# A change to a kernel

A Trainium2 kernel in raw Bass. Each change is traced through the code before it is run; then its result is given, and at the end why.

## The inputs

From the reference program:

~~~python
kernel_name = 'mk_hybrid_d1_jaxref_r4_156df9'
~~~

The reference program's inputs, by name, type and shape:

~~~text
L0_attn_a_x: float32 [2, 2048, 256]
L0_attn_a_Wq: float32 [16, 256, 16]
L0_attn_a_Wk: float32 [16, 256, 16]
L0_attn_a_Wv: float32 [16, 256, 16]
L0_attn_b_in_proj_w: float32 [8, 1024, 256]
L0_attn_b_conv_w: float32 [8, 512, 1, 4]
L0_attn_b_conv_b: float32 [8, 512]
L0_attn_b_out_proj_w: float32 [8, 256, 512]
L0_attn_b_router_w1: float32 [128, 256]
L0_attn_b_router_w2: float32 [8, 128]
L0_ffn_weight: float32 [256, 256]
~~~

## The kernel

This version passes the check below. Parts that the changes do not touch are left out, as marked.

~~~python
from contextlib import ExitStack
import numpy as np
import concourse.bass as bass
from concourse import mybir
F32 = mybir.dt.float32
F32R = mybir.dt.float32r
BF16 = mybir.dt.bfloat16
ALU = mybir.AluOpType
ACT = mybir.ActivationFunctionType
AX = mybir.AxisListType
P = 128
BATCH, SEQ, EMB = 2, 2048, 256
TOK = BATCH * SEQ
TILES = TOK // P
SBLK = TOK // 512
KC = EMB // P
HEADS, DH = 16, 16
# ... lines 18 to 23 left out
EPS = 1e-5
# ... lines 25 to 31 left out
def steps(eng, n):
    yield 0
    with eng.Fori(1, n) as i:
        yield i
def first(i):
    return isinstance(i, int) and i == 0
class Chain:
    def __init__(self, eng, sem, base=0):
        self.eng, self.sem, self.base, self.n = eng, sem, base, 0
    def __call__(self, ins):
# ... lines 42 to 203 stand in the diff
    for kb, (b, q) in enumerate(blocks):
        units = 4 * (q + 1)
        nb, nq = blocks[(kb + 1) % len(blocks)]
        maxes = [("max", nb, nq, qt, pair, ch) for qt in range(4) for pair in range(GRP // 2) for ch in range(nq + 1)]
        slots = GRP * units
        done = 0
        for u in range(units):
            for h in range(GRP):
# ... lines 212 to 224 left out
def phase_attention(nc, env, qk_parts, max_rows):
    with ExitStack() as ctx:
        def sb(name, shape, dt=F32):
            return ctx.enter_context(nc.sbuf_tensor("at_" + name, shape, dt))
        sem = env["sem"]
        ident, identb, mask_q, mask_k = env["ident"], env["identb"], env["mask_q"], env["mask_k"]
        res, v_all = env["res"], env["v_all"]
# ... lines 232 to 259 left out
        o_copied, turned, turn_chain = sem("at_o_copied"), sem("at_turned"), sem("at_turn_chain")
# ... lines 261 to 263 left out
        with nc.Block() as block:
            @block.sync
            def _(sp):
# ... lines 267 to 284 left out
            def _(pool):
                for b in range(BATCH):
                    pool.memset(vb[b][:, :, :, DH:], 1.0).then_inc(v_ones, 1)
                for g in steps(pool, NGRP):
                    for b in range(BATCH):
                        if not first(g):
                            pool.wait_ge(valued, item_end(b, g))
                        for t in range(KTILES):
                            ins = pool.tensor_copy(vb[b][:, t, :, 0:DH], v_all[:, b * KTILES + t, bass.ts(g, GRP), :])
                        ins.then_inc(v_copied[b], 1)
            @block.tensor
            def _(pe):
# ... lines 297 to 323 left out
                with pe.Fori(0, NGRP) as g:
                    s = m = v = n_lift = n_turn = 0
                    for step in order:
# ... lines 327 to 364 left out
                        else:
# ... lines 366 to 369 left out
                            ins.then_inc(turned, 1)
                            n_turn += 1
            @block.scalar
            def _(act):
                with act.Fori(0, NGRP) as g:
                    s = v = n = 0
                    for kind, b, q, u, h in [o for o in order if o[0] in ("score", "value")]:
# ... lines 377 to 385 left out
                        else:
                            v += 1
                            if u == 4 * q + 3:
                                act.wait_ge(valued, g * n_value + v)
                                if n:
                                    act.wait_ge(turned, g * n_block + n)
                                act.activation(o_t[:], ps_o[:], ACT.Copy).then_inc(o_copied, 1)
                                n += 1
            @block.vector
            def _(dve):
                def max_step(step, m, base):
                    _, b, q, qt, pair, ch = step
# ... lines 398 to 401 left out
                def lift(b, q, count, chain_base, max_base):
# ... lines 403 to 408 left out
                    dve.tensor_tensor(nm3[:, :, 2], nm_r[:], nm3[:, :, 1], ALU.subtract).then_inc(nm_ready, 1)
# ... lines 410 to 417 left out
                with dve.Fori(0, NGRP) as g:
                    m = n_lift = n_turn = 0
                    for step in order:
# ... lines 421 to 428 left out
                        elif kind == "turn":
                            dve.wait_ge(turned, g * n_block + n_turn + 1)
# ... lines 431 to 437 left out
                            link(dve.tensor_tensor(r, r, gain[:].rearrange("p t h d -> p t (h d)"), ALU.add))
                            n_turn += 1
def transposed_block(res, s):
    return res[:, bass.ts(s, 4), :].rearrange("p t d -> p (t d)").rearrange("p (c q) -> p c q", c=KC)
def phase_ffn(nc, env, name, w_t, untranspose, out=None):
    with ExitStack() as ctx:
        def sb(n, shape, dt=F32):
            return ctx.enter_context(nc.sbuf_tensor(f"{name}_{n}", shape, dt))
        def ps(n, shape):
# ... lines 447 to 472 stand in the diff
                sp.dma_start(w_raw[:], w_t.rearrange("(c p) n -> p c n", p=P)).then_inc(loaded, 16)
# ... lines 474 to 496 stand in the diff
                link(dve.tensor_scalar(nhalf[:], scale[:], -0.5, None, ALU.mult))
# ... lines 498 to 525 stand in the diff
                    for s in range(SBLK):
                        if s:
                            pe.wait_ge(joined, s)
                        for t in range(4):
                            for c in range(KC):
# ... lines 531 to 556 stand in the diff
            return ctx.enter_context(nc.sbuf_tensor("rt_" + n, shape, dt))
        def ps(n, shape):
            return ctx.enter_context(nc.psum_tensor("rt_" + n, shape, F32))
# ... lines 560 to 572 stand in the diff
        cand = sb("cand", [P, TILES, EXPERTS])
        pick1 = sb("pick1", [P, TILES, EXPERTS])
# ... lines 575 to 592 stand in the diff
                sp.dma_start(w1_raw[:], w1_t.rearrange("(c p) n -> p c n", p=P)).then_inc(loaded, 16)
                sp.dma_start(w2[:], w2_t).then_inc(loaded, 16)
                sp.wait_ge(comb_copied, 1)
                for half in range(2):
                    dst = comb_t[half * 16:(half + 1) * 16].rearrange("a e t -> (a e) t")
                    sp.dma_start(dst, comb_tt[:, half]).then_inc(stored, 16)
                sp.wait_ge(stored, 32)
            @block.gpsimd
# ... lines 601 to 638 stand in the diff
                def pick(out, top):
                    link(dve.tensor_reduce(top[:], lg[:], AX.X, ALU.max))
                    link(dve.tensor_tensor(out[:], lg[:], wide(top), ALU.not_equal))
                    link(dve.scalar_tensor_tensor(out=out[:], in0=out[:], scalar=float(EXPERTS), in1=idx[:],
                                                  op0=ALU.mult, op1=ALU.add))
                    link(dve.tensor_reduce(m2[:], out[:], AX.X, ALU.min))
                    link(dve.tensor_tensor(out[:], out[:], wide(m2), ALU.is_equal))
                link(dve.tensor_copy(lg[:], ps_l[:]))
                link(dve.tensor_reduce(m1[:], lg[:], AX.X, ALU.max))
                dve.tensor_tensor(cand[:], lg[:], wide(m1), ALU.subtract).then_inc(shifted, 1)
                dve.wait_ge(shifted, 1)
                pick(pick1, m1)
                link(dve.scalar_tensor_tensor(out=lg[:], in0=pick1[:], scalar=NEG, in1=lg[:],
                                              op0=ALU.mult, op1=ALU.add))
                pick(pick2, m1)
                link(dve.tensor_tensor(pick1[:], pick1[:], pick2[:], ALU.add))
                dve.wait_ge(exp_done, 1)
                link(dve.tensor_tensor(ex[:], ex[:], pick1[:], ALU.mult))
                link(dve.tensor_reduce(m1[:], ex[:], AX.X, ALU.add))
                link(dve.reciprocal(m2[:], m1[:]))
# ... lines 659 to 707 stand in the diff
            return ctx.enter_context(nc.sbuf_tensor("mx_" + n, shape, dt))
        def ps(n, shape):
            return ctx.enter_context(nc.psum_tensor("mx_" + n, shape, F32))
        def sem(n):
            return env["sem"]("mx_" + n)
        res, ht_hi, ht_lo = env["res"], env["ht_hi"], env["ht_lo"]
        WIN, WOUT = KC * 2 * INNER, CCH * EMB
# ... lines 715 to 717 left out
        w_raw = sb("w_raw", [P, WIN + WOUT])
        w_hi = sb("w_hi", [P, 2, WIN + WOUT], F32R)
        w_lo = sb("w_lo", [P, 2, WIN + WOUT], F32R)
# ... lines 721 to 730 left out
        part = sb("part", [P, KC, 512])
# ... lines 732 to 740 left out
        w_hi_done, w_lo_done, hist_zero = sem("w_hi"), sem("w_lo"), sem("hist_zero")
        x_made, z_made, o_made = sem("x_made"), sem("z_made"), sem("o_made")
        x_copied, gated, silu_done, hi_done = sem("x_copied"), sem("gated"), sem("silu"), sem("hi")
        tap, mul_done, lo_done = sem("tap"), sem("mul"), sem("lo")
        hist_done, weighted, added = sem("hist"), sem("weighted"), sem("added")
# ... lines 746 to 754 left out
        with nc.Block() as block:
            @block.sync
            def _(sp):
                sp.dma_start(cw[:], conv_w).then_inc(c_loaded, 16)
                sp.dma_start(cb[:], conv_b).then_inc(c_loaded, 16)
                sp.dma_start(keep[:], keep_hist).then_inc(c_loaded, 16)
                def load_weights(e):
                    sp.dma_start(w_raw[:, 0:WIN].rearrange("p (c n) -> p c n", c=KC),
                                 win_t[bass.ds(e, 1)].rearrange("a (c p) n -> p (a c) n", p=P)).then_inc(w_loaded, 16)
                    sp.dma_start(w_raw[:, WIN:].rearrange("p (c n) -> p c n", c=CCH),
                                 wout_t[bass.ds(e, 1)].rearrange("a (c p) n -> p (a c) n", p=P)).then_inc(w_loaded, 16)
                def turn(pair, last):
                    for par, e, s, j, n, prev in walk(sp, pair):
                        if isinstance(s, int) and s == 0:
                            sp.wait_ge(w_lo_done, (e + 1) * CCH)
                            load_weights(EXPERTS - 1 if last and par else e + 1)
                        sp.wait_ge(weighted, n + 1)
                        src = comb_t[bass.ds(s * 4, 4), bass.ds(e, 1), :].rearrange("a e t -> e a t")
                        sp.dma_start(comb[:, j].rearrange("p (a t) -> p a t", a=4), src.to_broadcast([P, 4, P]))\
                          .then_inc(comb_loaded[j], 16)
                load_weights(0)
                with sp.Fori(0, EXPERTS // 2 - 1) as pair:
                    turn(pair, False)
                turn(EXPERTS // 2 - 1, True)
            @block.tensor
            def _(pe):
                pe.sem_inc(o_made, ACT_BUFS)
                def gated_in(par, e, s, j, n, c):
# ... lines 783 to 786 left out
                    for out, made, freed, col in ((ps_x, x_made, x_copied, INNER), (ps_z, z_made, gated, 0)):
                        pe.wait_ge(freed, k + 1)
                        i = 0
                        for kc in range(KC):
                            hi, lo = (w_in(w, par, kc, col + c * P) for w in (w_hi, w_lo))
# ... lines 792 to 920 left out
                def low(n, c):
                    k = n * CCH + c
                    pool.wait_ge(hi_done, k + 1)
                    pool.tensor_tensor(act_lo[:, c], act_x[:, c % 2], act_hi[:, c].bitcast(F32), ALU.subtract)\
                        .then_inc(lo_done, 1)
# ... lines 926 to 949 left out
def transformer(nc, x, wq_t, wk_t, wv_t, win_t, conv_w, conv_b, wout_t, w1_t, w2_t, wf_t,
                identity, identity_b, mask_q, mask_k, max_rows, ones, keep_hist, out):
    qk_parts = nc.dram_tensor("qk_parts", [2, 3, EMB, TOK], BF16, kind="Internal").ap()
    comb_t = nc.dram_tensor("comb_t", [TILES, EXPERTS, P], F32, kind="Internal").ap()
    with ExitStack() as ctx:
        def keep(name, shape, dt=F32):
            return ctx.enter_context(nc.sbuf_tensor("sb_" + name, shape, dt))
        env = {"sem": lambda name: ctx.enter_context(nc.semaphore(name))}
        consts = {"ident": (identity, F32, P), "ones": (ones, F32, P), "identb": (identity_b, BF16, P),
                  "mask_q": (mask_q, BF16, P), "mask_k": (mask_k, BF16, P)}
        for name, (_, dt, n) in consts.items():
            env[name] = keep(name, [P, n], dt)
        env["res"] = keep("res", [P, TILES, EMB])
        env["const_loaded"], env["const_dmas"] = env["sem"]("const_loaded"), len(consts)
        with nc.Block() as block:
            @block.sync
            def _(sp):
                for name, (src, _, _) in consts.items():
                    sp.dma_start(env[name][:], src).then_inc(env["const_loaded"], 16)
                sp.wait_ge(env["const_loaded"], len(consts) * 16)
        with ExitStack() as attention:
            env["v_all"] = attention.enter_context(nc.sbuf_tensor("v_all", [P, TILES, HEADS, DH], F32))
# ... lines 972 to 975 left out
            env["ht_hi"] = mixture.enter_context(nc.sbuf_tensor("ht_hi", [P, KC, TOK], F32R))
            env["ht_lo"] = mixture.enter_context(nc.sbuf_tensor("ht_lo", [P, KC, TOK], F32R))
# ... lines 978 to 1013 left out
~~~

## The check

Each version is built for the chip and then run in the instruction-level simulator with its race detector on. The run must end, and the outputs must be finite and agree with the reference within bounds. A version can fail by a data race, a semaphore race, a deadlock, NaN or inf, wrong values, a read of memory that it has not written, or a refusal by the build. The simulator fills memory that was never written with NaN and refuses most reads of bytes that still belong to an earlier tile.

## Change 1, to the kernel above

~~~diff
--- before.py
+++ after.py
@@ -42,162 +42,222 @@
         ins.then_inc(self.sem, 1)
         self.n += 1
         self.eng.wait_ge(self.sem, self.base + self.n)
-def layernorm_stats(dve, x, work, link, var_ready, sqrt_done, k):
-    stats, mean, ve, rstd, tmp = work["stats"], work["mean"], work["ve"], work["rstd"], work["tmp"]
-    with dve.Fori(0, TILES) as i:
-        dve.bn_stats(stats[:, i, :], x[:, i, :]).then_inc(work["stats_sem"], 1)
-    dve.wait_ge(work["stats_sem"], TILES * (k + 1))
-    even, odd = stats[:, :, 1], stats[:, :, 4]
-    link(dve.tensor_tensor(mean[:], even, odd, ALU.add))
-    link(dve.tensor_scalar(mean[:], mean[:], 0.5, None, ALU.mult))
-    link(dve.tensor_tensor(tmp[:], even, odd, ALU.subtract))
-    link(dve.scalar_tensor_tensor(out=tmp[:], in0=tmp[:], scalar=0.25, in1=tmp[:], op0=ALU.mult, op1=ALU.mult))
-    link(dve.tensor_tensor(ve[:], stats[:, :, 2], stats[:, :, 5], ALU.add))
-    link(dve.scalar_tensor_tensor(out=ve[:], in0=ve[:], scalar=1.0 / EMB, in1=tmp[:], op0=ALU.mult, op1=ALU.add))
-    link(dve.tensor_scalar(ve[:], ve[:], EPS, None, ALU.add))
-    dve.tensor_copy(rstd[:], ve[:]).then_inc(var_ready, 1)
-    dve.wait_ge(sqrt_done, k + 1)
-    link(dve.reciprocal(rstd[:], work["root"][:]))
-    link(dve.tensor_tensor(tmp[:], rstd[:], rstd[:], ALU.mult))
-    link(dve.tensor_tensor(tmp[:], tmp[:], ve[:], ALU.mult))
-    link(dve.tensor_scalar(tmp[:], tmp[:], -0.5, 1.5, ALU.mult, ALU.add))
-    link(dve.tensor_tensor(rstd[:], rstd[:], tmp[:], ALU.mult))
-def layernorm_root(act, work, var_ready, sqrt_done, k):
-    act.wait_ge(var_ready, k + 1)
-    act.activation(work["root"][:], work["rstd"][:], ACT.Sqrt).then_inc(sqrt_done, 1)
-def layernorm_buffers(sb, sem, name):
-    w = {"stats": sb(name + "_stats", [P, TILES, 6])}
-    for n in ("mean", "ve", "rstd", "tmp", "root"):
-        w[n] = sb(f"{name}_{n}", [P, TILES])
-    w["stats_sem"] = sem(name + "_stats_sem")
-    return w
+def pipeline(eng, step):
+    with eng.Fori(0, SBLK // 2 - 1) as h:
+        for j in range(2):
+            step(h * 2 + j, j, True, False)
+    step(SBLK - 2, 0, False, False)
+    step(SBLK - 1, 1, False, True)
+class Norm:
+    def __init__(self, env, name, sb, ps, used=None, per=1, outputs=None):
+        sem = env["sem"]
+        self.used, self.per = used, per
+        self.env, self.res, self.outputs = env, env["res"], outputs
+        self.stats = sb("stats", [P, 2, 4, 6])
+        self.mean, self.var, self.tmp = (sb(n, [P, 2, 4]) for n in ("mean", "var", "tmp"))
+        self.rstd, self.root, self.sq, self.scaled = (sb(n, [P, 2, 4]) for n in ("rstd", "root", "sq", "scaled"))
+        self.eps, self.nhalf, self.threehalf, self.power = (sb("n_" + n, [P, 4]) for n in ("eps", "nhalf", "threehalf", "power"))
+        self.xn = sb("xn", [P, 2, 4, EMB])
+        if outputs is None:
+            self.xt_hi = sb("xt_hi", [P, 2, KC, 512], F32R)
+            self.xt_lo = sb("xt_lo", [P, 2, KC, 512], F32R)
+        self.ps_t = ps("ps_t", [P, KC, 512])
+        for n in ("var_chain", "var_ready", "root_chain", "root_done", "normed", "transposed", "high_done",
+                  "low_done", "set"):
+            setattr(self, n + "_s", sem(f"{name}_{n}"))
+    def hi(self, i, j):
+        return self.xt_hi[:, j] if self.outputs is None else self.outputs[0][:, :, bass.ds(i * 512, 512)]
+    def lo(self, i, j):
+        return self.xt_lo[:, j] if self.outputs is None else self.outputs[1][:, :, bass.ds(i * 512, 512)]
+    def constants(self, pool):
+        for buf, value in ((self.eps, EPS), (self.nhalf, -0.5), (self.threehalf, 1.5), (self.power, -0.5)):
+            pool.memset(buf[:], value).then_inc(self.set_s, 1)
+        pool.wait_ge(self.set_s, 4)
+    def root_of(self, pool, i, j):
+        link = Chain(pool, self.root_chain_s, i * 6)
+        y, sq, sc = self.root[:, j], self.sq[:, j], self.scaled[:, j]
+        pool.wait_ge(self.var_ready_s, i + 1)
+        link(pool.tensor_tensor(sc, self.var[:, j], self.eps[:], ALU.add))
+        link(pool.tensor_tensor(y, sc, self.power[:], ALU.pow))
+        link(pool.tensor_tensor(sq, y, y, ALU.mult))
+        link(pool.tensor_tensor(sq, sq, sc, ALU.mult))
+        link(pool.tensor_tensor(sq, sq, self.nhalf[:], ALU.mult))
+        link(pool.tensor_tensor(sq, sq, self.threehalf[:], ALU.add))
+        pool.tensor_tensor(self.rstd[:, j], y, sq, ALU.mult).then_inc(self.root_done_s, 1)
+    def norm(self, dve, i, j):
+        link = Chain(dve, self.var_chain_s, i * 6)
+        st = self.stats[:, j]
+        for t in range(4):
+            ins = dve.bn_stats(st[:, t], self.res[:, i * 4 + t, :])
+        link(ins)
+        even, odd = st[:, :, 1], st[:, :, 4]
+        mean, var, tmp = self.mean[:, j], self.var[:, j], self.tmp[:, j]
+        link(dve.tensor_tensor(mean, even, odd, ALU.add))
+        link(dve.tensor_scalar(mean, mean, 0.5, None, ALU.mult))
+        link(dve.tensor_tensor(tmp, even, odd, ALU.subtract))
+        link(dve.scalar_tensor_tensor(out=tmp, in0=tmp, scalar=0.25, in1=tmp, op0=ALU.mult, op1=ALU.mult))
+        link(dve.tensor_tensor(var, st[:, :, 2], st[:, :, 5], ALU.add))
+        dve.scalar_tensor_tensor(out=var, in0=var, scalar=1.0 / EMB, in1=tmp, op0=ALU.mult, op1=ALU.add)\
+           .then_inc(self.var_ready_s, 1)
+    def apply(self, dve, i, j):
+        dve.wait_ge(self.root_done_s, i + 1)
+        dve.wait_ge(self.transposed_s, i + 1)
+        for t in range(4):
+            ins = dve.tensor_scalar(self.xn[:, j, t], self.res[:, i * 4 + t, :], self.mean[:, j, t:t + 1],
+                                    self.rstd[:, j, t:t + 1], ALU.subtract, ALU.mult)
+        ins.then_inc(self.normed_s, 1)
+    def turn(self, pe, i, j):
+        pe.wait_ge(self.normed_s, i + 1)
+        pe.wait_ge(self.low_done_s, i + 1)
+        for c in range(KC):
+            for t in range(4):
+                ins = pe.transpose(self.ps_t[:, c, t * P:(t + 1) * P], self.xn[:, j, t, c * P:(c + 1) * P],
+                                   self.env["ident"][:])
+        ins.then_inc(self.transposed_s, 1)
+    def high(self, act, i, j):
+        act.wait_ge(self.transposed_s, i + 1 + 2)
+        if self.used is not None:
+            act.wait_ge(self.used, (i + 1) * self.per)
+        act.activation(self.hi(i, j), self.ps_t[:], ACT.Copy).then_inc(self.high_done_s, 1)
+    def low(self, dve, i, j):
+        dve.wait_ge(self.high_done_s, i + 1)
+        dve.tensor_tensor(self.lo(i, j), self.ps_t[:], self.hi(i, j).bitcast(F32), ALU.subtract)\
+           .then_inc(self.low_done_s, 1)
+    def wait_parts(self, pe, i):
+        pe.wait_ge(self.low_done_s, i + 1 + 1)
 def phase_project(nc, env, x, wq_t, wk_t, wv_t, qk_parts):
     with ExitStack() as ctx:
         def sb(name, shape, dt=F32):
             return ctx.enter_context(nc.sbuf_tensor("pj_" + name, shape, dt))
-        sem = env["sem"]
-        ident = env["ident"]
+        def ps(name, shape):
+            return ctx.enter_context(nc.psum_tensor("pj_" + name, shape, F32))
+        def sem(name):
+            return env["sem"]("pj_" + name)
         res, v_all = env["res"], env["v_all"]
-        ln = layernorm_buffers(sb, sem, "ln1")
         w_raw = sb("w_raw", [P, 3, KC, EMB])
         w_hi = sb("w_hi", [P, 3, KC, EMB], F32R)
         w_lo = sb("w_lo", [P, 3, KC, EMB], F32R)
-        xn = sb("xn", [P, 4, EMB])
-        xt_hi = sb("xt_hi", [P, KC, 512], F32R)
-        xt_lo = sb("xt_lo", [P, KC, 512], F32R)
-        part = sb("part", [P, 4, 3, 512], BF16)
+        part = sb("part", [P, 2, 4, 3, 512], BF16)
         rest = sb("rest", [P, 4, 512])
-        ps_t = ctx.enter_context(nc.psum_tensor("pj_ps_t", [P, KC, 512], F32))
-        ps_p = ctx.enter_context(nc.psum_tensor("pj_ps_p", [P, 6, 512], F32))
-        loaded_x, loaded_w, loaded_c = sem("pj_loaded_x"), sem("pj_loaded_w"), env["const_loaded"]
-        var_ready, sqrt_done = sem("pj_var"), sem("pj_sqrt")
-        w_hi_done, w_lo_done = sem("pj_w_hi"), sem("pj_w_lo")
-        normed, transposed = sem("pj_normed"), sem("pj_transposed")
-        hi_done, lo_done, projected = sem("pj_hi"), sem("pj_lo"), sem("pj_projected")
-        first_done, rest_done, mid_done, low_done = sem("pj_first"), sem("pj_rest"), sem("pj_mid"), sem("pj_low")
-        v_done, stored, chain = sem("pj_v_done"), sem("pj_stored"), sem("pj_chain")
+        ps_p = ps("ps_p", [P, 6, 512])
+        loaded_x, loaded_w, loaded_c = sem("loaded_x"), sem("loaded_w"), env["const_loaded"]
+        w_hi_done, w_lo_done = sem("w_hi"), sem("w_lo")
+        projected, first_done, rest_done, mid_done, low_done = (
+            sem("projected"), sem("first"), sem("rest"), sem("mid"), sem("low"))
+        norm = Norm(env, "pj_n", sb, ps, projected, 6)
+        v_done, stored = sem("v_done"), [sem("stored0"), sem("stored1")]
         with nc.Block() as block:
             @block.sync
             def _(sp):
+                for j in range(2):
+                    sp.sem_inc(stored[j], 64)
                 xv = x.rearrange("b (n p) d -> p (b n) d", p=P)
-                sp.dma_start(res[:, 0:TILES // 2, :], xv[:, 0:TILES // 2, :]).then_inc(loaded_x, 16)
-                sp.dma_start(res[:, TILES // 2:, :], xv[:, TILES // 2:, :]).then_inc(loaded_x, 16)
-                for j, w in enumerate((wq_t, wk_t, wv_t)):
-                    sp.dma_start(w_raw[:, j], w.rearrange("(c p) n -> p c n", p=P)).then_inc(loaded_w, 16)
-                for s in steps(sp, SBLK):
+                for s in range(SBLK):
+                    sp.dma_start(res[:, 4 * s:4 * s + 4, :], xv[:, 4 * s:4 * s + 4, :]).then_inc(loaded_x, 16)
+                    if s < 3:
+                        w = (wq_t, wk_t, wv_t)[s]
+                        sp.dma_start(w_raw[:, s], w.rearrange("(c p) n -> p c n", p=P)).then_inc(loaded_w, 16)
+                def step(i, p, more, last):
                     for j in range(4):
-                        sp.wait_ge(first_done, s * 4 + j + 1)
-                        sp.wait_ge(mid_done, s * 4 + j + 1)
-                        sp.wait_ge(low_done, s * 4 + j + 1)
-                        dst = qk_parts[j // 2, :, (j % 2) * P:(j % 2 + 1) * P, bass.ts(s, 512)]
-                        sp.dma_start(dst.rearrange("a p t -> p a t"), part[:, j]).then_inc(stored, 16)
-                sp.wait_ge(stored, SBLK * 4 * 16)
+                        dst = qk_parts[j // 2, :, (j % 2) * P:(j % 2 + 1) * P, bass.ds(i * 512, 512)]
+                        sp.wait_ge(low_done, i * 4 + j + 1 + 4)
+                        sp.dma_start(dst.rearrange("a p t -> p a t"), part[:, p, j]).then_inc(stored[p], 16)
+                pipeline(sp, step)
+                for j in range(2):
+                    sp.wait_ge(stored[j], (SBLK // 2 + 1) * 64)
             @block.scalar
             def _(act):
+                act.sem_inc(v_done, 2)
                 act.wait_ge(loaded_w, 48)
                 act.activation(w_hi[:], w_raw[:], ACT.Copy).then_inc(w_hi_done, 1)
-                layernorm_root(act, ln, var_ready, sqrt_done, 0)
-                for s in steps(act, SBLK):
-                    act.wait_ge(transposed, s + 1)
-                    if not first(s):
-                        act.wait_ge(projected, s * 6)
-                    act.activation(xt_hi[:], ps_t[:], ACT.Copy).then_inc(hi_done, 1)
+                norm.high(act, 0, 0)
+                def step(i, p, more, last):
+                    if not last:
+                        norm.high(act, i + 1, 1 - p)
+                    act.wait_ge(stored[p], (i - p) * 32 + 64)
                     for j in range(4):
-                        act.wait_ge(projected, s * 6 + j + 1)
-                        if not first(s):
-                            act.wait_ge(stored, (s * 4) * 16)
-                        act.activation(part[:, j, 0], ps_p[:, j], ACT.Copy).then_inc(first_done, 1)
+                        act.wait_ge(projected, i * 6 + j + 1 + 12)
+                        act.activation(part[:, p, j, 0], ps_p[:, j], ACT.Copy).then_inc(first_done, 1)
+                    for j in range(2):
+                        act.wait_ge(projected, i * 6 + j + 5 + 12)
+                        act.activation(v_all[:, bass.ds(i * 4 + 2 * j, 2), :, :].rearrange("p a h d -> p (a h d)"),
+                                       ps_p[:, 4 + j], ACT.Copy).then_inc(v_done, 1)
                     for j in range(4):
-                        act.wait_ge(rest_done, s * 4 + j + 1)
-                        act.activation(part[:, j, 1], rest[:, j], ACT.Copy).then_inc(mid_done, 1)
-                    for j in range(2):
-                        act.wait_ge(projected, s * 6 + 5 + j)
-                        act.activation(v_all[:, bass.ds(s * 4 + 2 * j, 2), :, :].rearrange("p a h d -> p (a h d)"),
-                                       ps_p[:, 4 + j], ACT.Copy).then_inc(v_done, 1)
+                        act.wait_ge(rest_done, i * 4 + j + 1 + 4)
+                        act.activation(part[:, p, j, 1], rest[:, j], ACT.Copy).then_inc(mid_done, 1)
+                pipeline(act, step)
             @block.gpsimd
             def _(pool):
-                for s in steps(pool, SBLK):
+                pool.sem_inc(low_done, 4)
+                norm.constants(pool)
+                norm.root_of(pool, 0, 0)
+                norm.root_of(pool, 1, 1)
+                def step(i, p, more, last):
+                    if more:
+                        norm.root_of(pool, i + 2, p)
                     for j in range(4):
-                        pool.wait_ge(mid_done, s * 4 + j + 1)
-                        pool.tensor_tensor(part[:, j, 2], rest[:, j], part[:, j, 1], ALU.subtract).then_inc(low_done, 1)
+                        pool.wait_ge(mid_done, i * 4 + j + 1)
+                        pool.tensor_tensor(part[:, p, j, 2], rest[:, j], part[:, p, j, 1], ALU.subtract)\
+                            .then_inc(low_done, 1)
+                pipeline(pool, step)
             @block.vector
             def _(dve):
-                link = Chain(dve, chain)
-                dve.wait_ge(loaded_x, 32)
+                dve.sem_inc(rest_done, 4)
+                for i in range(2):
+                    dve.wait_ge(loaded_x, 16 * (i + 1))
+                    norm.norm(dve, i, i)
+                    norm.apply(dve, i, i)
                 dve.wait_ge(w_hi_done, 1)
                 dve.tensor_tensor(w_lo[:], w_raw[:], w_hi[:].bitcast(F32), ALU.subtract).then_inc(w_lo_done, 1)
-                layernorm_stats(dve, res, ln, link, var_ready, sqrt_done, 0)
-                for s in steps(dve, SBLK):
-                    if not first(s):
-                        dve.wait_ge(transposed, s)
-                    for t in range(4):
-                        i = s * 4 + t
-                        ins = dve.tensor_scalar(xn[:, t], res[:, i, :], ln["mean"][:, bass.ds(i, 1)],
-                                                ln["rstd"][:, bass.ds(i, 1)], ALU.subtract, ALU.mult)
-                    ins.then_inc(normed, 1)
-                    dve.wait_ge(hi_done, s + 1)
-                    dve.tensor_tensor(xt_lo[:], ps_t[:], xt_hi[:].bitcast(F32), ALU.subtract).then_inc(lo_done, 1)
+                norm.low(dve, 0, 0)
+                dve.wait_ge(loaded_x, 16 * SBLK)
+                def step(i, p, more, last):
+                    if not last:
+                        norm.low(dve, i + 1, 1 - p)
+                    if more:
+                        norm.norm(dve, i + 2, p)
                     for j in range(4):
-                        dve.wait_ge(first_done, s * 4 + j + 1)
-                        if not first(s):
-                            dve.wait_ge(low_done, s * 4 - 3 + j)
-                        dve.tensor_tensor(rest[:, j], ps_p[:, j], part[:, j, 0], ALU.subtract).then_inc(rest_done, 1)
+                        dve.wait_ge(first_done, i * 4 + j + 1)
+                        dve.wait_ge(low_done, i * 4 + j + 1)
+                        dve.tensor_tensor(rest[:, j], ps_p[:, j], part[:, p, j, 0], ALU.subtract).then_inc(rest_done, 1)
+                        if j == 0 and more:
+                            norm.apply(dve, i + 2, p)
+                pipeline(dve, step)
             @block.tensor
             def _(pe):
+                pe.sem_inc(norm.transposed_s, 2)
+                pe.sem_inc(norm.low_done_s, 1)
+                pe.sem_inc(projected, 12)
                 pe.wait_ge(loaded_c, env["const_dmas"] * 16)
+                norm.turn(pe, 0, 0)
                 pe.wait_ge(w_lo_done, 1)
-                for s in steps(pe, SBLK):
-                    pe.wait_ge(normed, s + 1)
-                    if not first(s):
-                        pe.wait_ge(lo_done, s)
-                    for c in range(KC):
-                        for t in range(4):
-                            ins = pe.transpose(ps_t[:, c, t * P:(t + 1) * P], xn[:, t, c * P:(c + 1) * P], ident[:])
-                    ins.then_inc(transposed, 1)
-                    pe.wait_ge(lo_done, s + 1)
+                def step(i, p, more, last):
+                    if not last:
+                        norm.turn(pe, i + 1, 1 - p)
+                    norm.wait_parts(pe, i)
+                    hi, lo = norm.xt_hi[:, p], norm.xt_lo[:, p]
                     for j in range(4):
-                        if not first(s):
-                            pe.wait_ge(rest_done, s * 4 - 3 + j)
+                        pe.wait_ge(rest_done, i * 4 + j + 1)
                         n = 0
                         for c in range(KC):
                             cols = slice((j % 2) * P, (j % 2 + 1) * P)
-                            for a, b in ((w_hi, xt_hi), (w_hi, xt_lo), (w_lo, xt_hi)):
+                            for a, b in ((w_hi, hi), (w_hi, lo), (w_lo, hi)):
                                 ins = pe.matmul(ps_p[:, j], a[:, j // 2, c, cols], b[:, c],
                                                 start=(n == 0), stop=(n == 3 * KC - 1))
                                 n += 1
                         ins.then_inc(projected, 1)
                     for j in range(2):
-                        if not first(s):
-                            pe.wait_ge(v_done, s * 2 - 1 + j)
+                        pe.wait_ge(v_done, i * 2 + j + 1)
                         for t in range(2):
                             n = 0
                             tok = slice((2 * j + t) * P, (2 * j + t + 1) * P)
                             for c in range(KC):
-                                for a, b in ((xt_hi, w_hi), (xt_lo, w_hi), (xt_hi, w_lo)):
+                                for a, b in ((hi, w_hi), (lo, w_hi), (hi, w_lo)):
                                     ins = pe.matmul(ps_p[:, 4 + j, t * EMB:(t + 1) * EMB], a[:, c, tok], b[:, 2, c],
                                                     start=(n == 0), stop=(n == 3 * KC - 1))
                                     n += 1
                         ins.then_inc(projected, 1)
+                pipeline(pe, step)
 def attention_order():
     blocks = [(b, q) for b in range(BATCH) for q in range(QBLK)]
     order = []
@@ -447,26 +507,19 @@
             return ctx.enter_context(nc.psum_tensor(f"{name}_{n}", shape, F32))
         def sem(n):
             return env["sem"](f"{name}_{n}")
-        ident, ones = env["ident"], env["ones"]
-        res = env["res"]
-        ln = layernorm_buffers(sb, env["sem"], name + "_ln")
+        ident, ones, res = env["ident"], env["ones"], env["res"]
         w_raw = sb("w_raw", [P, KC, EMB])
         w_tern = sb("w_tern", [P, KC, EMB], F32R)
         below = sb("below", [P, KC, EMB])
         absum = sb("absum", [P, 1])
         scale, half, nhalf = sb("scale", [P, 1]), sb("half", [P, 1]), sb("nhalf", [P, 1])
-        xn = sb("xn", [P, 4, EMB])
-        xt_hi = sb("xt_hi", [P, KC, 512], F32R)
-        xt_lo = sb("xt_lo", [P, KC, 512], F32R)
-        ps_t = ps("ps_t", [P, KC, 512])
         ps_f = ps("ps_f", [P, 4, EMB])
         ps_w = ps("ps_w", [P, 512])
         ps_a = ps("ps_a", [P, 4, EMB])
-        loaded, summed, total = sem("loaded"), sem("summed"), sem("total")
-        tern, var_ready, sqrt_done = sem("tern"), sem("var"), sem("sqrt")
-        normed, transposed, hi_done, lo_done = sem("normed"), sem("transposed"), sem("hi"), sem("lo")
+        loaded, summed, total, tern = sem("loaded"), sem("summed"), sem("total"), sem("tern")
         made, added, chain = sem("made"), sem("added"), sem("chain")
         turned, joined, stored = sem("turned"), sem("joined"), sem("stored")
+        norm = Norm(env, name + "_n", sb, ps, made)
         with nc.Block() as block:
             @block.sync
             def _(sp):
@@ -474,23 +527,41 @@
                 if out is not None:
                     ov = out.rearrange("b (n p) d -> p (b n) d", p=P)
                     with sp.Fori(0, SBLK) as s:
-                        sp.wait_ge(added, s + 1)
+                        sp.wait_ge(added, s + 1 + 1)
                         sp.dma_start(ov[:, bass.ts(s, 4), :], res[:, bass.ts(s, 4), :]).then_inc(stored, 16)
                     sp.wait_ge(stored, SBLK * 16)
             @block.scalar
             def _(act):
-                layernorm_root(act, ln, var_ready, sqrt_done, 0)
-                for s in steps(act, SBLK):
-                    act.wait_ge(transposed, s + 1)
-                    if not first(s):
-                        act.wait_ge(made, s)
-                    act.activation(xt_hi[:], ps_t[:], ACT.Copy).then_inc(hi_done, 1)
+                if untranspose:
+                    for s in range(SBLK):
+                        act.wait_ge(turned, s + 1)
+                        act.activation(res[:, 4 * s:4 * s + 4, :], ps_a[:], ACT.Copy).then_inc(joined, 1)
+                norm.high(act, 0, 0)
+                def step(i, p, more, last):
+                    if not last:
+                        norm.high(act, i + 1, 1 - p)
+                pipeline(act, step)
+            @block.gpsimd
+            def _(pool):
+                norm.constants(pool)
+                norm.root_of(pool, 0, 0)
+                norm.root_of(pool, 1, 1)
+                def step(i, p, more, last):
+                    if more:
+                        norm.root_of(pool, i + 2, p)
+                pipeline(pool, step)
             @block.vector
             def _(dve):
+                dve.sem_inc(added, 1)
                 link = Chain(dve, chain)
                 dve.wait_ge(loaded, 16)
                 link(dve.tensor_reduce(absum[:], w_raw[:], AX.XY, ALU.add, apply_absolute_value=True))
                 dve.tensor_copy(half[:], absum[:]).then_inc(summed, 1)
+                for i in range(2):
+                    if untranspose:
+                        dve.wait_ge(joined, i + 1)
+                    norm.norm(dve, i, i)
+                    norm.apply(dve, i, i)
                 dve.wait_ge(total, 1)
                 link(dve.tensor_scalar(scale[:], ps_w[:, 0:1], 1.0 / (EMB * EMB), EPS, ALU.mult, ALU.max))
                 link(dve.tensor_scalar(half[:], scale[:], 0.5, None, ALU.mult))
@@ -498,28 +569,26 @@
                 link(dve.tensor_scalar(below[:], w_raw[:], nhalf[:, 0:1], None, ALU.is_lt))
                 dve.scalar_tensor_tensor(out=w_tern[:], in0=w_raw[:], scalar=half[:, 0:1], in1=below[:],
                                          op0=ALU.is_gt, op1=ALU.subtract).then_inc(tern, 1)
+                norm.low(dve, 0, 0)
                 if untranspose:
-                    with dve.Fori(0, SBLK) as s:
-                        dve.wait_ge(turned, s + 1)
-                        dve.tensor_copy(res[:, bass.ts(s, 4), :], ps_a[:]).then_inc(joined, 1)
                     dve.wait_ge(joined, SBLK)
-                layernorm_stats(dve, res, ln, link, var_ready, sqrt_done, 0)
-                for s in steps(dve, SBLK):
-                    if not first(s):
-                        dve.wait_ge(transposed, s)
-                    for t in range(4):
-                        i = s * 4 + t
-                        ins = dve.tensor_scalar(xn[:, t], res[:, i, :], ln["mean"][:, bass.ds(i, 1)],
-                                                ln["rstd"][:, bass.ds(i, 1)], ALU.subtract, ALU.mult)
-                    ins.then_inc(normed, 1)
-                    dve.wait_ge(hi_done, s + 1)
-                    dve.tensor_tensor(xt_lo[:], ps_t[:], xt_hi[:].bitcast(F32), ALU.subtract).then_inc(lo_done, 1)
-                    dve.wait_ge(made, s + 1)
-                    r = res[:, bass.ds(s * 4, 4), :]
+                def step(i, p, more, last):
+                    if not last:
+                        norm.low(dve, i + 1, 1 - p)
+                    if more:
+                        norm.norm(dve, i + 2, p)
+                    dve.wait_ge(made, i + 1 + 2)
+                    r = res[:, bass.ds(i * 4, 4), :]
                     dve.scalar_tensor_tensor(out=r, in0=ps_f[:], scalar=scale[:, 0:1], in1=r,
                                              op0=ALU.mult, op1=ALU.add).then_inc(added, 1)
+                    if more:
+                        norm.apply(dve, i + 2, p)
+                pipeline(dve, step)
             @block.tensor
             def _(pe):
+                pe.sem_inc(norm.transposed_s, 2)
+                pe.sem_inc(norm.low_done_s, 1)
+                pe.sem_inc(made, 2)
                 pe.wait_ge(summed, 1)
                 pe.matmul(ps_w[:, 0:1], ones[:], half[:], start=True, stop=True).then_inc(total, 1)
                 if untranspose:
@@ -531,26 +600,22 @@
                                 ins = pe.transpose(ps_a[:, t, c * P:(c + 1) * P],
                                                    transposed_block(res, s)[:, c, t * P:(t + 1) * P], ident[:])
                         ins.then_inc(turned, 1)
+                norm.turn(pe, 0, 0)
                 pe.wait_ge(tern, 1)
-                for s in steps(pe, SBLK):
-                    pe.wait_ge(normed, s + 1)
-                    if not first(s):
-                        pe.wait_ge(lo_done, s)
-                    for c in range(KC):
-                        for t in range(4):
-                            ins = pe.transpose(ps_t[:, c, t * P:(t + 1) * P], xn[:, t, c * P:(c + 1) * P], ident[:])
-                    ins.then_inc(transposed, 1)
-                    pe.wait_ge(lo_done, s + 1)
-                    if not first(s):
-                        pe.wait_ge(added, s)
+                def step(i, p, more, last):
+                    if not last:
+                        norm.turn(pe, i + 1, 1 - p)
+                    norm.wait_parts(pe, i)
+                    pe.wait_ge(added, i + 1)
                     for t in range(4):
                         n = 0
                         for c in range(KC):
-                            for a in (xt_hi, xt_lo):
-                                ins = pe.matmul(ps_f[:, t], a[:, c, t * P:(t + 1) * P], w_tern[:, c],
+                            for a in (norm.xt_hi, norm.xt_lo):
+                                ins = pe.matmul(ps_f[:, t], a[:, p, c, t * P:(t + 1) * P], w_tern[:, c],
                                                 start=(n == 0), stop=(n == 2 * KC - 1))
                                 n += 1
                     ins.then_inc(made, 1)
+                pipeline(pe, step)
 def phase_router(nc, env, w1_t, w2_t, comb_t):
     with ExitStack() as ctx:
         def sb(n, shape, dt=F32):
@@ -560,13 +625,13 @@
         def sem(n):
             return env["sem"]("rt_" + n)
         ident, res, ht_hi, ht_lo = env["ident"], env["res"], env["ht_hi"], env["ht_lo"]
-        ln = layernorm_buffers(sb, env["sem"], "rt_ln")
+        norm = Norm(env, "rt_n", sb, ps, outputs=(ht_hi, ht_lo))
         w1_raw = sb("w1_raw", [P, KC, RH])
         w1_hi = sb("w1_hi", [P, KC, RH], F32R)
         w1_lo = sb("w1_lo", [P, KC, RH], F32R)
         w2 = sb("w2", [P, EXPERTS])
-        xn = sb("xn", [P, 4, EMB])
-        rh = sb("rh", [P, 512])
+        res_cur = sb("res_cur", [P, 2, 4, EMB])
+        rh = sb("rh", [P, 2, 512])
         lg = sb("lg", [P, TILES, EXPERTS])
         ex = sb("ex", [P, TILES, EXPERTS])
         idx = sb("idx", [P, TILES, EXPERTS])
@@ -575,18 +640,16 @@
         pick2 = sb("pick2", [P, TILES, EXPERTS])
         m1, m2 = sb("m1", [P, TILES]), sb("m2", [P, TILES])
         comb_tt = sb("comb_tt", [P, 2, P])
-        ps_t = ps("ps_t", [P, KC, 512])
         ps_r = ps("ps_r", [P, 512])
         ps_l = ps("ps_l", [P, TILES, EXPERTS])
         ps_b = ps("ps_b", [P, KC, 512])
         ps_c = ps("ps_c", [P, 2, P])
         loaded, w1_hi_done, w1_lo_done = sem("loaded"), sem("w1_hi"), sem("w1_lo")
-        var_ready, sqrt_done = sem("var"), sem("sqrt")
-        normed, transposed, hi_done, lo_done = sem("normed"), sem("transposed"), sem("hi"), sem("lo")
         hidden, silu_done, logit = sem("hidden"), sem("silu"), sem("logit")
         shifted, exp_done, comb_done, comb_turned, comb_copied = (
             sem("shifted"), sem("exp"), sem("comb"), sem("comb_turned"), sem("comb_copied"))
-        turned, kept, chain, stored, idx_done = sem("turned"), sem("kept"), sem("chain"), sem("stored"), sem("idx")
+        moved, turned, kept = sem("moved"), sem("turned"), sem("kept")
+        chain, stored, idx_done = sem("chain"), sem("stored"), sem("idx")
         with nc.Block() as block:
             @block.sync
             def _(sp):
@@ -601,38 +664,50 @@
             def _(pool):
                 pool.iota(idx[:], pattern=[[0, TILES], [1, EXPERTS]], base=0, channel_multiplier=0,
                           allow_small_or_imprecise_dtypes=True).then_inc(idx_done, 1)
+                norm.constants(pool)
+                norm.root_of(pool, 0, 0)
+                norm.root_of(pool, 1, 1)
+                def step(i, p, more, last):
+                    if more:
+                        norm.root_of(pool, i + 2, p)
+                    pool.wait_ge(turned, i + 1)
+                    pool.tensor_copy(res_cur[:, p], res[:, bass.ds(i * 4, 4), :]).then_inc(moved, 1)
+                pipeline(pool, step)
             @block.scalar
             def _(act):
+                act.sem_inc(silu_done, 1)
+                act.sem_inc(kept, 1)
                 act.wait_ge(loaded, 32)
                 act.activation(w1_hi[:], w1_raw[:], ACT.Copy).then_inc(w1_hi_done, 1)
-                layernorm_root(act, ln, var_ready, sqrt_done, 0)
-                for s in steps(act, SBLK):
-                    act.wait_ge(transposed, s + 1)
-                    act.activation(ht_hi[:, :, bass.ts(s, 512)], ps_t[:], ACT.Copy).then_inc(hi_done, 1)
-                    act.wait_ge(hidden, s + 1)
-                    if not first(s):
-                        act.wait_ge(logit, s)
-                    act.activation(rh[:], ps_r[:], ACT.Silu).then_inc(silu_done, 1)
+                norm.high(act, 0, 0)
+                def step(i, p, more, last):
+                    if not last:
+                        norm.high(act, i + 1, 1 - p)
+                    act.wait_ge(hidden, i + 1)
+                    act.wait_ge(logit, i + 1)
+                    act.activation(rh[:, p], ps_r[:], ACT.Silu).then_inc(silu_done, 1)
+                    act.wait_ge(turned, i + 1 + 2)
+                    act.activation(transposed_block(res, i), ps_b[:], ACT.Copy).then_inc(kept, 1)
+                pipeline(act, step)
                 act.wait_ge(shifted, 1)
                 act.activation(ex[:], cand[:], ACT.Exp).then_inc(exp_done, 1)
             @block.vector
             def _(dve):
                 link = Chain(dve, chain)
+                for i in range(2):
+                    norm.norm(dve, i, i)
+                    norm.apply(dve, i, i)
                 dve.wait_ge(w1_hi_done, 1)
                 dve.tensor_tensor(w1_lo[:], w1_raw[:], w1_hi[:].bitcast(F32), ALU.subtract).then_inc(w1_lo_done, 1)
-                layernorm_stats(dve, res, ln, link, var_ready, sqrt_done, 0)
-                for s in steps(dve, SBLK):
-                    if not first(s):
-                        dve.wait_ge(transposed, s)
-                    for t in range(4):
-                        i = s * 4 + t
-                        ins = dve.tensor_scalar(xn[:, t], res[:, i, :], ln["mean"][:, bass.ds(i, 1)],
-                                                ln["rstd"][:, bass.ds(i, 1)], ALU.subtract, ALU.mult)
-                    ins.then_inc(normed, 1)
-                    dve.wait_ge(hi_done, s + 1)
-                    dve.tensor_tensor(ht_lo[:, :, bass.ts(s, 512)], ps_t[:], ht_hi[:, :, bass.ts(s, 512)].bitcast(F32),
-                                      ALU.subtract).then_inc(lo_done, 1)
-                dve.wait_ge(logit, SBLK)
+                norm.low(dve, 0, 0)
+                def step(i, p, more, last):
+                    if not last:
+                        norm.low(dve, i + 1, 1 - p)
+                    if more:
+                        norm.norm(dve, i + 2, p)
+                        norm.apply(dve, i + 2, p)
+                pipeline(dve, step)
+                dve.wait_ge(logit, SBLK + 2)
                 dve.wait_ge(idx_done, 1)
                 def wide(a):
                     return a[:].unsqueeze(2).to_broadcast([P, TILES, EXPERTS])
@@ -659,49 +734,44 @@
                 dve.tensor_tensor(ex[:], ex[:], wide(m2), ALU.mult).then_inc(comb_done, 1)
                 dve.wait_ge(comb_turned, 1)
                 dve.tensor_copy(comb_tt[:], ps_c[:]).then_inc(comb_copied, 1)
-                for s in range(SBLK):
-                    dve.wait_ge(turned, s + 1)
-                    dve.tensor_copy(transposed_block(res, s), ps_b[:]).then_inc(kept, 1)
             @block.tensor
             def _(pe):
+                pe.sem_inc(norm.transposed_s, 2)
+                pe.sem_inc(norm.low_done_s, 1)
+                pe.sem_inc(logit, 2)
+                pe.sem_inc(turned, 2)
+                norm.turn(pe, 0, 0)
                 pe.wait_ge(w1_lo_done, 1)
-                for s in steps(pe, SBLK):
-                    pe.wait_ge(normed, s + 1)
-                    if not first(s):
-                        pe.wait_ge(lo_done, s)
-                    for c in range(KC):
-                        for t in range(4):
-                            ins = pe.transpose(ps_t[:, c, t * P:(t + 1) * P], xn[:, t, c * P:(c + 1) * P], ident[:])
-                    ins.then_inc(transposed, 1)
-                    pe.wait_ge(lo_done, s + 1)
-                    if not first(s):
-                        pe.wait_ge(silu_done, s)
+                def step(i, p, more, last):
+                    if not last:
+                        norm.turn(pe, i + 1, 1 - p)
+                    norm.wait_parts(pe, i)
+                    pe.wait_ge(silu_done, i + 1)
                     n = 0
                     for c in range(KC):
                         for a, b in ((w1_hi, ht_hi), (w1_hi, ht_lo), (w1_lo, ht_hi)):
-                            ins = pe.matmul(ps_r[:], a[:, c], b[:, c, bass.ts(s, 512)],
+                            ins = pe.matmul(ps_r[:], a[:, c], b[:, c, bass.ds(i * 512, 512)],
                                             start=(n == 0), stop=(n == 3 * KC - 1))
                             n += 1
                     ins.then_inc(hidden, 1)
-                    pe.wait_ge(silu_done, s + 1)
+                    pe.wait_ge(kept, i + 1)
+                    pe.wait_ge(moved, i + 1)
                     for t in range(4):
-                        ins = pe.matmul(ps_l[:, bass.ds(s * 4 + t, 1), :].rearrange("p a e -> p (a e)"),
-                                        rh[:, t * P:(t + 1) * P], w2[:], start=True, stop=True)
-                    ins.then_inc(logit, 1)
-                for s in range(SBLK):
-                    if s:
-                        pe.wait_ge(kept, s)
-                    for c in range(KC):
-                        for t in range(4):
-                            ins = pe.transpose(ps_b[:, c, t * P:(t + 1) * P], res[:, 4 * s + t, c * P:(c + 1) * P],
+                        for c in range(KC):
+                            ins = pe.transpose(ps_b[:, c, t * P:(t + 1) * P], res_cur[:, p, t, c * P:(c + 1) * P],
                                                ident[:])
                     ins.then_inc(turned, 1)
-                    if s == 0:
-                        pe.wait_ge(comb_done, 1)
-                        for half in range(2):
-                            ins = pe.transpose(ps_c[:, half], ex[:, half * 16:(half + 1) * 16, :]
-                                               .rearrange("p a e -> p (a e)"), ident[:])
-                        ins.then_inc(comb_turned, 1)
+                    pe.wait_ge(silu_done, i + 1 + 1)
+                    for t in range(4):
+                        ins = pe.matmul(ps_l[:, bass.ds(i * 4 + t, 1), :].rearrange("p a e -> p (a e)"),
+                                        rh[:, p, t * P:(t + 1) * P], w2[:], start=True, stop=True)
+                    ins.then_inc(logit, 1)
+                pipeline(pe, step)
+                pe.wait_ge(comb_done, 1)
+                for half in range(2):
+                    ins = pe.transpose(ps_c[:, half], ex[:, half * 16:(half + 1) * 16, :]
+                                       .rearrange("p a e -> p (a e)"), ident[:])
+                ins.then_inc(comb_turned, 1)
 def phase_mixture(nc, env, win_t, conv_w, conv_b, wout_t, comb_t, keep_hist):
     with ExitStack() as ctx:
         def sb(n, shape, dt=F32):
~~~

### Trace

**Step 1. Hunks in order.**
- `pipeline` is new: Fori over h = 0..2 with j = 0,1, then static steps 6 and 7 (SBLK = 4096/512 = 8).
- `Norm` is new: two-deep stats, mean, var, rstd and xn, optional two-deep xt_hi/xt_lo, one ps_t (2 banks), 9 semaphores. The root moves to gpsimd.
- `phase_project`: part becomes two-deep. `stored` splits in two. x is loaded by eight DMAs on `loaded_x`. Credits are given by `sem_inc`.
- `phase_ffn` buffers and bodies: `made` and `added` get credits, and act writes res from ps_a.
- `phase_router`: res_cur is new and rh is two-deep. `moved`, `turned` and `kept` now run inside the pipeline.

**Step 2. Norm, counted by hand.** Credits are transposed_s = 2 and low_done_s = 1, both from PE.
- `turn(0)` waits normed ≥ 1, low_done ≥ 1. `high(0)` waits transposed ≥ 3, which is 2 plus turn 0. `low(0)` waits high_done ≥ 1. `wait_parts(0)` waits low_done ≥ 2.
- `turn(1)` waits low_done ≥ 2, so ps_t is free.
- `apply(2)` waits transposed ≥ 3, so xn[:,0] has been read.
- For i = 7, `high` waits 10 = 2 + 8.

low_done_s has two incrementing engines. DVE's first increment follows high(0), which follows turn(0), which follows PE's credit, so the order is fixed.

**Step 3. Chains and small buffers.** `norm` makes six links (bn_stats, mean, mean, tmp, tmp, var) against base i*6, and `root_of` also makes six. Is var[:,p] overwritten while Pool reads it? `apply(i)` waited root_done i+1 before `norm(i+2)`. Is rstd[:,p] overwritten while DVE reads it? `root_of(i+2)` waits var_ready i+3, which sits after `apply(i)` on the in-order DVE queue. The constants are covered by `pool.wait_ge(self.set_s, 4)`.

All gpsimd operands are SBUF fp32, so the PSUM prohibition is not touched. On `ALU.pow` in a gpsimd `tensor_tensor` the Trainium skill does not say. That stays a small risk of refusal.

**Step 4. Project loads.** The writer is:
`for s in range(SBLK): sp.dma_start(res[:, 4*s:4*s+4, :], ...).then_inc(loaded_x, 16)`.
sp never waits between these eight transfers, and the three weight loads go to another semaphore. The reader is:
`for i in range(2): dve.wait_ge(loaded_x, 16 * (i + 1))`, followed by `bn_stats` on res[:, i*4+t, :].

Can 16 be reached without block 0? With eight DMAs in flight the final count is 128. Under the Trainium skill's DMA page ("Why a DMA increments its semaphore by 16 and not by 1"), each transfer's increments come from up to 16 engines finishing independently. Two transfers sharing a semaphore let an early completion of the later one fill the count for the earlier one. For example, 15 increments of block 0 plus one of block 1 meet the first wait while one engine's partitions of block 0 are unwritten. The second wait, at 32, has the same flaw with blocks 2 to 7.

Does another line order it? Before its first norm DVE does only `sem_inc(rest_done, 4)` and that wait. The consts are on another semaphore, in an earlier block. `dve.wait_ge(loaded_x, 16 * SBLK)` takes the full total but comes after both norms and applies. The removed code waited 32 for two DMAs of 16, the full total. So the new wait is one that different increments can meet.

**Step 5. Other DMA counts, for contrast.** `stored[p]`: credit 64, then the wait (i-p)*32+64. For i = 0 that is 64. For i = 2 it is 128 = 64 + 4·16, every store of that slot issued so far. For i = 6 it is 256 and the final wait is 320 = 5·64. The next stores to slot p depend on act passing this wait, so these totals are full ones. `loaded_w` 48 is full. FFN `stored` is waited at 128 only. Only `loaded_x` is taken partially in the changed lines.

**Step 6. Project dataflow.**
- `projected` credit 12: `high(2)` waits 18, block 0 finished. act waits 13 for j = 0 of block 0 and 18 for the last V.
- `rest_done` credit 4: PE at i = 1, j = 0 waits 5, so bank j has been read by DVE, and by act through first_done.
- `low_done` credit 4: DVE at i = 1, j = 0 waits 5, so rest[:,0] is free. sp waits 5 for part j = 0 of block 0, and the chain first → rest → mid → low carries the act writes.
- `v_done` credit 2: PE at i = 1 waits 3.

Can the pipeline cycle? PE's turn(i+1) needs apply(i+1), done in DVE step i-1 after first_done j = 0 of block i-1, which needs only PE step i-1. Pool's root_of(i+2) follows the lows of block i-1, already fed. No cycle appears.

**Step 7. FFN.** `made` credit 2: DVE waits 3 for block 0, and `high(2)` waits 3. `added` credit 1: PE waits i+1, sp waits s+2. With untranspose, act writes res block s after turned s+1, DVE waits joined 1, 2 and then 8, and PE waits joined s before reusing ps_a. act completes all eight before high(0), while PE completes all eight before turn(0), so these agree.

**Step 8. Router.** Is res block i overwritten too early by act? Its write waits turned i+3. That transpose waited moved i+1, and turn(i) had waited DVE's apply(i). res_cur[:,0] at i = 2 waits turned 3, block 0 transposed. rh[:,0] at i = 2 waits logit 3. `kept` credit 1 protects ps_b, and silu_done credit 1 protects ps_r. DVE's final logit wait is 10 = 2 + 8.

ps_l and ps_b now run side by side. If the allocator packed ps_l (1 KiB) into ps_b's first bank, act's ps_b read would meet PE's ps_l write. The removed code already let PE write ps_b, after its last `logit`, beside DVE's read of ps_l with no wait between them, and that version passed. The allocator is not printed, so this remains a lesser doubt.

**Step 9. Space.** Project adds about 12 KiB for part, 4 for xn and 8 for xt against 208 KiB. Its visible tensors come to roughly 140 KiB. PSUM totals do not grow.

**Step 10. Weighing.** The one concrete defect is `dve.wait_ge(loaded_x, 16 * (i + 1))` with up to eight transfers outstanding on that semaphore. It is met first, at the first vector wait of the first phase. It should be reported as a semaphore race rather than a plain data race, because the threshold itself is ambiguous. What could save the version is a detector that treats transfers on one queue as completing in order. Behind it rank the unproved `pow` on gpsimd and the bank doubt. The expectation is failure by a semaphore race.

Verdict before the run: it fails with a semaphore race (chance of passing: 32 in 100).

### Result

The version failed with a semaphore race.

~~~text
SemaphoreRace: DVE (I-552) waits for semaphore $101 pj_loaded_x >= 16, which can be met by SP (I-75) (incremented it to 16) and also by SP (I-83) (incremented it to 96): on hardware the wait may pass after either.
~~~

## Trying a fix

Step 4 found it: DVE (I-552) is the wait for 16 on `pj_loaded_x`; SP's I-75, raising the count to 16, and I-83, raising it to 96, are loads in flight together. Blocks 0 and 1 each need their own semaphore; the remaining six may share one awaited in full.

~~~diff
--- before.py
+++ after.py
@@ -141,5 +141,6 @@
         rest = sb("rest", [P, 4, 512])
         ps_p = ps("ps_p", [P, 6, 512])
-        loaded_x, loaded_w, loaded_c = sem("loaded_x"), sem("loaded_w"), env["const_loaded"]
+        loaded_x = [sem("loaded_x0"), sem("loaded_x1"), sem("loaded_x2")]
+        loaded_w, loaded_c = sem("loaded_w"), env["const_loaded"]
         w_hi_done, w_lo_done = sem("w_hi"), sem("w_lo")
         projected, first_done, rest_done, mid_done, low_done = (
@@ -154,5 +155,6 @@
                 xv = x.rearrange("b (n p) d -> p (b n) d", p=P)
                 for s in range(SBLK):
-                    sp.dma_start(res[:, 4 * s:4 * s + 4, :], xv[:, 4 * s:4 * s + 4, :]).then_inc(loaded_x, 16)
+                    sp.dma_start(res[:, 4 * s:4 * s + 4, :], xv[:, 4 * s:4 * s + 4, :])\
+                        .then_inc(loaded_x[min(s, 2)], 16)
                     if s < 3:
                         w = (wq_t, wk_t, wv_t)[s]
@@ -205,5 +207,5 @@
                 dve.sem_inc(rest_done, 4)
                 for i in range(2):
-                    dve.wait_ge(loaded_x, 16 * (i + 1))
+                    dve.wait_ge(loaded_x[i], 16)
                     norm.norm(dve, i, i)
                     norm.apply(dve, i, i)
@@ -211,5 +213,5 @@
                 dve.tensor_tensor(w_lo[:], w_raw[:], w_hi[:].bitcast(F32), ALU.subtract).then_inc(w_lo_done, 1)
                 norm.low(dve, 0, 0)
-                dve.wait_ge(loaded_x, 16 * SBLK)
+                dve.wait_ge(loaded_x[2], 16 * (SBLK - 2))
                 def step(i, p, more, last):
                     if not last:
~~~

Each early wait now has exactly one transfer behind it, and the wait for 96 needs all six remaining transfers, so no other increment can meet any of them. Two more semaphores are taken; the printed phases seem to leave room, though left-out lines hide the exact count. The larger risk is a later fault that the first vector wait hid, such as a PSUM or credit mistake in the new pipelines, yet the recounted credits agree. Chance of passing: 77 in 100.

The patched version passed the check.

The run confirms that the three semaphores fit and that nothing behind the first vector wait fails the check; the version was not run on a chip. The patch cures the fault and keeps the eight loads in flight and the early start on blocks 0 and 1. It gives up nothing but two semaphores. "Blocks 0 and 1 each need their own semaphore" is too strong: `sp` waiting after each of the first two loads would also order them.

## Why change 1 failed

The deciding rule is in the Trainium skill's DMA page: a transfer finishes on up to 16 engines independently, so a count shows that its data landed only where no increment beyond those counted can help to reach it. Here nothing orders the eight loads against one another or after the wait. Before the change, `dve.wait_ge(loaded_x, 32)` was the sum of both loads of `res`.

A chip could be harmed too: early increments from later blocks can pass the wait while part of block 0 is still unwritten. That skill page reports stale partitions from this pattern on trn2. This kernel on a chip: not run.

The trace in hindsight. The verdict was right, and step 4 decided it. Step 5 rightly set the waits for full totals apart from this one.

One sentence in step 3 is too wide. "All gpsimd operands are SBUF fp32" holds for `Norm`, but in the project phase `pool.tensor_tensor(part[:, p, j, 2], rest[:, j], part[:, p, j, 1], ALU.subtract)` reads and writes `part`, which is `BF16`. The operands are still in SBUF, so the point about PSUM stands and the verdict does not depend on it.

The message settles the doubt in step 10 about a detector that takes one queue's transfers as completing in order: it does not. The patched version keeps `ALU.pow` on gpsimd and the same `ps_l` and `ps_b` traffic, so neither doubt stops it in the build or the simulator. For the chip both remain not run. The bank doubt in step 8 rested on an allocator that is not printed.

To carry over. When one load is split into several DMAs so that compute can start early, compare each wait with the increments issued on its semaphore. An increment that the wait does not count is safe when it is ordered after the wait or after the increments that the wait counts. Where it is ordered after neither, the count does not identify which transfer landed.
